# A change to a kernel

A Trainium2 kernel in raw Bass. Each change is traced through the code before it is run; then its result is given, and at the end why.

## The inputs

From the reference program:

~~~python
kernel_name = 'mk_adj_ffn_d1_adj_r2_2ec9cd'
~~~

The reference program's inputs, by name, type and shape:

~~~text
x: float32 [4096, 128]
adj: int32 [4096, 4096]
L0_gnn_inlayer2: float32 [4096, 128]
L0_gnn_W: float32 [128, 128]
L0_gnn_b: float32 [128]
L0_gnn_w1: float32 [128]
L0_gnn_b1: float32 [1]
L0_gnn_w2: float32 [128]
L0_gnn_b2: float32 [1]
L0_ffn_gate_w: float32 [128, 8]
L0_ffn_gate_b: float32 [8]
L0_ffn_W1: float32 [8, 128, 256]
L0_ffn_b1: float32 [8, 256]
L0_ffn_W2: float32 [8, 256, 128]
L0_ffn_b2: float32 [8, 128]
~~~

## The kernel

This version passes the check below. Parts that the changes do not touch are left out, as marked.

~~~python
from contextlib import ExitStack
import concourse.bass as bass
from concourse import mybir
P = 128
ALU = mybir.AluOpType
ACT = mybir.ActivationFunctionType
F32 = mybir.dt.float32
F16 = mybir.dt.float16
U8 = mybir.dt.uint8
U32 = mybir.dt.uint32
I32 = mybir.dt.int32
AX_X = mybir.AxisListType.X
RMAX = bass.bass_isa.ReduceOp.max
SLOPE = 0.01
STEEP = 1.0 - SLOPE
LN_EPS = 1e-5
X_SCALE = 1024.0
W_SCALE = 256.0
C_SCALE = 64.0
ROUND = 2.0 ** 23
C_LIFT = 10.0
Y_LIFT = 8.25
BELOW = 1.0 - 2.0 ** -11
def gnn_moe_kernel(nc, x, adj, in2, gnn_w, gnn_b, gnn_w1, gnn_b1, gnn_w2, gnn_b2,
                   gate_w, gate_b, W1, b1, W2, b2, sorted_x, choice_y, out):
    N, D = x.shape
    E, _, H = W1.shape
    NK = N // P
    ST = 512
    NS = N // ST
    TS = ST // P
    Q = 4
    QJ = N // Q
    NB = QJ // P
    PR = 128
    NP = ST // PR
    PS_ = PR // 32
    SLOTS = 8
    STEPS = 8
    CR = 5
    FC = H // P
    LAG = 2
    RW = D + 4
    TW = 256
    TP = TW // P
    XR = 12
    YR = 12
    HR = 3
    HRD = 3
    GR = 3
    HEAD = 6
    CH = 4
    GROUP = ((0, CH * TS), (CH * TS, HEAD * TS), (HEAD * TS, HEAD * TS + TS), (HEAD * TS + TS, NK))
    NT = (2 * HEAD * ST + E * (TW - 1)) // TW
    STEPS_D = [(s, e) for s in range(HEAD, NS) for e in range(E)]
    ND = len(STEPS_D)
    NT1 = CH * ST * 2 // TW + E - 1
    FIRST = 6
    AIDED = 5
    ITEMS = [("dense", j) for j in range(FIRST)] + [("tile", t) for t in range(NT)] + [("dense", j) for j in range(FIRST, ND)]
    assert D == P and NS % 2 == 0 and FC == 2 and SLOTS == 2 * NP and TP == 2
    assert sorted_x.shape == (NT * TW, RW) and choice_y.shape == (2 * N + YR * TP * P, D)
    with ExitStack() as ctx:
        def sb(name, shape, dt=F32):
            return ctx.enter_context(nc.sbuf_tensor(name, shape, dt))
        def sem(name):
            return ctx.enter_context(nc.semaphore(name))
        bank = ctx.enter_context(nc.psum_tensor("bank", [P, 8, 512], F32))
        maskT = sb("maskT", [P, 2, ST // 32, NB, 32, 4], U8)
        mask = sb("mask", [P, SLOTS, PS_, QJ], U8)
        g_row = sb("g_row", [P, N])
        Y = sb("Y", [P, NK, D])
        x2 = sb("x2", [P, NK, D])
        share1 = sb("share1", [P, N])
        rows = sb("rows", [P, NK, RW])
        share3 = sb("share3", [P, N])
        c = sb("c", [P, CR, ST])
        w1h = sb("w1h", [P, E, H], F16)
        w1l = sb("w1l", [P, E, H], F16)
        w2hl = sb("w2hl", [P, E * FC, 2, D], F16)
        r_word = sb("r_word", [P, NK])
        halves_of = lambda w: w.bitcast(F16).rearrange("p (n v) -> p n v", v=2)
        g_hi, g_lo = (halves_of(g_row[:])[:, :, v] for v in (1, 0))
        r_hi, r_lo = (halves_of(r_word[:])[:, :, v] for v in (1, 0))
        c_hi, c_lo = (c[:].bitcast(F16).rearrange("p r (n v) -> p r n v", v=2)[:, :, :, v] for v in (1, 0))
        y_hi, y_lo = (Y[:].bitcast(F16)[:, :, v * D:v * D + D] for v in range(2))
# ... lines 87 to 126 left out
        all_rows = sb("all_rows", [P, D])
        oT = sb("oT", [P, ST])
        empty = sb("empty", [P, ST], F16)
        steep_e = sb("steep_e", [P, 1])
        all_h = sb("all_h", [P, D + 1], F16)
# ... lines 132 to 139 left out
        xs = sb("xs", [P, TS, D])
        xT = sb("xT", [P, 2, ST], F16)
        g_raw = [w[:].rearrange("p t d -> p (t d)") for w in (xs, xn2)]
        gate_sb = sb("gate_sb", [P, E])
# ... lines 144 to 160 left out
        def carve(words):
            at[0] += words
            return hid[:, at[0] - words:at[0]]
# ... lines 164 to 166 left out
        xtT = carve(2 * TW).bitcast(F16).rearrange("p (r v t) -> p r v t", r=2, v=2)
        hd = carve(GR * FC * ST).rearrange("p (r f t) -> p r f t", r=GR, f=FC)
        hw = HR * FC * TW // 2
        h = g_row[:, 0:2 * FC * TW].rearrange("p (r f t) -> p r f t", r=2, f=FC)
        hh, hl = (g_row[:, 2 * FC * TW + v * hw:2 * FC * TW + (v + 1) * hw].bitcast(F16).rearrange(
            "p (r f t) -> p r f t", r=HR, f=FC) for v in range(2))
        y_sb = Y[:].rearrange("p k d -> p (k d)")[:, 0:YR * TP * D].rearrange("p (r s d) -> p r s d", r=YR, s=TP)
        at32 = maskT[:].rearrange("p a b c d e -> p (a b c d e)").bitcast(F32)
        hdw = HRD * FC * ST // 2
        hdh, hdl = (at32[:, v * hdw:(v + 1) * hdw].bitcast(F16).rearrange("p (r f t) -> p r f t", r=HRD, f=FC) for v in range(2))
        yin = [w.rearrange("p (v t d) -> p v t d", v=2, t=TS) for w in
               [at32[:, 2 * hdw + 2 * ST * i:2 * hdw + 2 * ST * i + 2 * ST] for i in range(5)]
               + [Y[:].rearrange("p k d -> p (k d)")[:, YR * TP * D:YR * TP * D + 2 * ST]]]
        gr = share1[:, :]
        lg = gr[:, 0:256].rearrange("p (n e) -> p n e", e=E)
# ... lines 182 to 208 left out
        fill = share3[:, 0:YR * TP * RW].rearrange("p (n w) -> p n w", w=RW)
        xTd = [share3[:, w:w + ST].bitcast(F16).rearrange("p (v t) -> p v t", v=2) for w in (YR * TP * RW, 0, ST)]
        xT_of = lambda s: xT[:] if s < HEAD else xTd[s - HEAD]
        b2_raw = gr[0:1, 3072:3072 + E * D]
        b2_low = share3[0:1, YR * TP * RW:YR * TP * RW + E * D // 2].bitcast(F16)
# ... lines 214 to 222 left out
        adj_in = [sem(f"adj_in{i}") for i in range(2)]
        adj_part = [sem(f"adj_part{i}") for i in range(8)]
        pool_const = sem("pool_const")
        pool_step = sem("pool_step")
        dve_const = sem("dve_const")
        brep_done = sem("brep_done")
        gc_done = sem("gc_done")
        S_step = sem("S_step")
        b2_in = sem("b2_in")
        b2_hi = sem("b2_hi")
        b2_lo = sem("b2_lo")
        b2_split = sem("b2_split")
        ranks_const = sem("ranks_const")
        fill_made = sem("fill_made")
        filled = sem("filled")
        g_copied = sem("g_copied")
        in2t_ready = sem("in2t_ready")
        in2t_act = sem("in2t_act")
        fcol_made = sem("fcol_made")
        pmax_ready = sem("pmax_ready")
        amax_ready = sem("amax_ready")
        bias_ready = sem("bias_ready")
        f1row_ready = sem("f1row_ready")
        grow_ready = sem("grow_ready")
        ru_exp = sem("ru_exp")
        mv1_ready = sem("mv1_ready")
        sd1_ready = sem("sd1_ready")
        nmrs_ready = sem("nmrs_ready")
        rs1_ready = sem("rs1_ready")
        S_ready = sem("S_ready")
        xin_made = sem("xin_made")
        all_ready = sem("all_ready")
        yf_made = sem("yf_made")
        yh_made = sem("yh_made")
        yl_first = sem("yl_first")
        yl_made = sem("yl_made")
        ghi_made = sem("ghi_made")
        glo_first = sem("glo_first")
        glo_made = sem("glo_made")
        w_step = sem("w_step")
        wsplit = sem("wsplit")
        gate_split = sem("gate_split")
        whi_made = sem("whi_made")
        b1_ready = sem("b1_ready")
        b1_copied = sem("b1_copied")
        dve_step = sem("dve_step")
        turned = sem("turned")
        c_ready = sem("c_ready")
        c_used = sem("c_used")
        oT_copied = sem("oT_copied")
        n_ready = sem("n_ready")
        post_step = sem("post_step")
        empty_ready = sem("empty_ready")
        mv2_ready = sem("mv2_ready")
        sd2_ready = sem("sd2_ready")
        rinv_ready = sem("rinv_ready")
        att_ready = sem("att_ready")
        xs_ready = sem("xs_ready")
        xn2_ready = sem("xn2_ready")
        xt_ready = sem("xt_ready")
        x2_kept = sem("x2_kept")
        nmr_ready = sem("nmr_ready")
        lgp_ready = sem("lgp_ready")
        lg_kept = sem("lg_kept")
        xld_ready = sem("xld_ready")
        xtok_ready = sem("xtok_ready")
        xtc_ready = sem("xtc_ready")
        lgd_ready = sem("lgd_ready")
        pr_ready = sem("pr_ready")
        sel_ready = sem("sel_ready")
        rank_ready = sem("rank_ready")
        slot_ready = sem("slot_ready")
        cw_ready = sem("cw_ready")
        expert_ready = sem("expert_ready")
        ids_moved = sem("ids_moved")
        sorted_in = [sem(f"sorted_in{v}") for v in range(2)]
        xt_in = [sem(f"xt_in{i}") for i in range(XR)]
        turned_x = sem("turned_x")
        xtT_ready = sem("xtT_ready")
        h_ready = sem("h_ready")
        gelu_done = sem("gelu_done")
        hh_done = sem("hh_done")
        hl_done = sem("hl_done")
        ffn2_done = sem("ffn2_done")
        y_done = sem("y_done")
        y_out = [sem(f"y_out{i}") for i in range(YR)]
        dh_ready = sem("dh_ready")
        dgelu_done = sem("dgelu_done")
        dhigh_done = sem("dhigh_done")
        dlow_done = sem("dlow_done")
        d2_done = sem("d2_done")
        dadded = sem("dadded")
        yin_in = [sem(f"yin_in{i}") for i in range(HEAD)]
        first_added = sem("first_added")
        out_added = sem("out_added")
        late_added = sem("late_added")
        late_out = sem("late_out")
        out_done = sem("out_done")
        def need(eng, s, v):
            if not (isinstance(v, int) and v <= 0):
                eng.wait_ge(s, v)
        def by_chunk(t):
            return t.rearrange("(q b a e) d -> q a b e d", q=Q, b=NB, a=32, e=4)
        dst_k = lambda t, q: t[32 * q:32 * q + 32].rearrange("a (b e) d -> a b (e d)", e=4)
        by_k = lambda t: t.rearrange("(p k) d -> p k d", p=P)
        adj_v = adj.rearrange("(t s i) (q j) -> t q i s j", s=ST // 32, i=32, q=Q)
        out_v = out.rearrange("(n t p) d -> n p t d", t=TS, p=P)
        sums = bank[:, 5:8:2, :].rearrange("p b (t c) -> p b t c", c=256)
        ROWS = (1, 2, 5, 6, 7, 4)
        AHEAD = 8
        TURN = (0, 1, 2, 5)
        HB = (2, 4)
        TX = 3
        EARLY = 2
        YB = (6, 1)
        HD = ((2, 3), (4, 0))
        CHOOSE = 12
        block = ctx.enter_context(nc.Block())
        @block.sync
        def _(sp):
            half = NK // 2
            sp.dma_start(W_sb[:], gnn_w).then_inc(small_in, 16)
            for v, src in enumerate((gnn_w1, gnn_w2)):
                sp.dma_start(w_col[:, v:v + 1], src.rearrange("(p a) -> p a", a=1)).then_inc(small_in, 16)
            for n in range(2):
                part = slice(n * half, (n + 1) * half)
                sp.dma_start(in2_j[:, part], by_k(in2)[:, part]).then_inc(in2_in[n], 16)
            sp.wait_ge(f1row_ready, NB)
            sp.dma_start(x2[:], x.rearrange("(n p) d -> p n d", p=P)).then_inc(xn_in, 16)
            sp.wait_ge(c_used, NK)
            sp.wait_ge(yh_made, NK // 4)
            sp.wait_ge(S_ready, 1)
            sp.wait_ge(adj_in[0], 64)
            sp.dma_start(w1raw, W1.rearrange("e d f -> d e f")).then_inc(w_in, 16)
            sp.dma_start(w2raw, W2.rearrange("e (c f) d -> f (e c) d", c=FC)).then_inc(w_in, 16)
            sp.dma_start(b2_raw, b2.rearrange("(a e) d -> a (e d)", a=1)).then_inc(b2_in, 16)
            sp.wait_ge(b2_lo, 1)
            sp.dma_start(b2hl[1:2], b2_low).then_inc(b2_split, 16)
            sp.wait_ge(fill_made, 1)
            sorted_p = sorted_x.rearrange("(n p) w -> p n w", p=P)
            for n0 in range(0, NT * TP, YR * TP):
                n1 = min(n0 + YR * TP, NT * TP)
                sp.dma_start(sorted_p[:, n0:n1], fill[:, 0:n1 - n0]).then_inc(filled, 16)
            def store_dense(s):
                sp.wait_ge(dadded, (s - HEAD + 1) * E)
                sp.dma_start(out_v[s], x2[:, s * TS:s * TS + TS, :]).then_inc(out_done, 16)
            for t in range(NT):
                if t == 0:
# ... lines 371 to 394 left out
        def _(pool):
# ... lines 396 to 415 left out
            pool.tensor_scalar(upper[:], lower[:], -1.0, 1.0, ALU.mult, ALU.add).then_inc(pool_step, 1)
            def load_adj(s, par):
                need(pool, turned, (s - 1) * NP)
                for q in range(Q):
                    pool.dma_start(mask[32 * q:32 * q + 32, par * NP:par * NP + NP].rearrange("a p s j -> a (p s) j"),
                                   adj_v[s, q]).then_inc(adj_in[par], 16)
            for n in range(2):
                part = slice(n * NB // 2, (n + 1) * NB // 2)
                for q in range(Q):
                    pool.dma_start(dst_k(x_j, q)[:, part],
# ... lines 426 to 434 left out
            def split(raw, hi, lo, done):
                n, splits[0] = splits[0], splits[0] + 1
                pool.tensor_scalar(raw, raw, W_SCALE, None, ALU.mult).then_inc(w_step, 1)
                pool.wait_ge(w_step, 2 * n + 1)
                pool.tensor_copy(hi, raw).then_inc(w_step, 1)
                pool.wait_ge(w_step, 2 * n + 2)
                pool.tensor_tensor(lo, raw, hi, ALU.subtract).then_inc(done, 1)
# ... lines 442 to 459 left out
            for q in range(1, NK // 4):
                pool.wait_ge(yh_made, q + 1)
                pool.tensor_tensor(y_lo[:, 4 * q:4 * q + 4], yf[:, 4 * q:4 * q + 4], y_hi[:, 4 * q:4 * q + 4],
                                   ALU.subtract).then_inc(yl_made, 1)
            for b in range(1, NB):
                pool.wait_ge(ghi_made, b + 1)
                part = slice(ST * b, ST * b + ST)
                pool.tensor_tensor(g_lo[:, part], g_raw[b % 2], g_hi[:, part], ALU.subtract).then_inc(glo_made, 1)
            load_adj(3, 1)
            def place_row(v, n):
                pool.indirect_dma_start(out=sorted_x, out_offset=bass.IndirectOffsetOnAxis(ap=slot_i[:, v, n:n + 1].bitcast(U32), axis=0),
                                        in_=rows[:, n], in_offset=None).then_inc(sorted_in[v], 16)
            def second_ids(r):
                n0, n1 = GROUP[r]
                pool.wait_ge(sorted_in[0], 16 * n1)
                pool.tensor_scalar(row_id[:, n0:n1], row_id[:, n0:n1], float(N), None, ALU.add)
                pool.tensor_copy(share[:, 0, n0:n1], share[:, 1, n0:n1]).then_inc(ids_moved, 1)
                pool.wait_ge(ids_moved, r + 1)
            def place_choice(t):
                pool.wait_ge(y_done, t + 1)
                for i in range(TP):
                    pool.indirect_dma_start(out=choice_y, out_offset=bass.IndirectOffsetOnAxis(ap=xt_id[:, t % XR, i, D:D + 1].bitcast(U32), axis=0),
                                            in_=y_sb[:, t % YR, i], in_offset=None).then_inc(y_out[t % YR], 16)
            def add_own(s):
                part = slice(s * TS, s * TS + TS)
                pool.wait_ge(att_ready, s + 1)
                if s == 0:
                    pool.wait_ge(xn_in, 16)
                pool.tensor_tensor(x2[:, part], x2[:, part], xs[:], ALU.add).then_inc(xs_ready, 1)
            def low_rows(s):
                part = slice(s * TS, s * TS + TS)
                pool.wait_ge(xtok_ready, s + 1)
                pool.tensor_tensor(rows16[:, part, D:2 * D], xn2[:], rows16[:, part, 0:D], ALU.subtract).then_inc(xld_ready, 1)
# ... lines 493 to 530 left out
        def _(act):
            small = [                     (b_col[:], gnn_b.rearrange("(p a) -> p a", a=1)),
                     (gb12[:, 0:1], gnn_b1.rearrange("(p a) -> p a", a=1).partition_broadcast(P)),
                     (gb12[:, 1:2], gnn_b2.rearrange("(p a) -> p a", a=1).partition_broadcast(P)),
                     (gate_sb[:], gate_w), (gateb_sb[:], gate_b.rearrange("(a e) -> a e", a=1).partition_broadcast(P)),
                     (b1_sb[:], b1.rearrange("e (c f) -> (e c) f", c=FC)),
                     ]
            for n, (dst, src) in enumerate(small):
                if len(src.shape) == 3:
                    src = src.rearrange("p a e -> p (a e)")
                act.dma_start(dst, src).then_inc(small_in if n < 1 else late_in, 16)
            act.wait_ge(dve_const, 1)
            in2T_t = in2T.rearrange("d (b e q a1 a0) -> d a0 e q b a1", a0=8, e=4, q=Q, b=NB)
            for b in range(NB):
                act.wait_ge(in2t_ready, b + 1)
                act.activation(in2T_t[:, b], bank[:, TURN[b % 4], :].rearrange("p (e q b a) -> p e q b a", e=4, q=Q, b=NB),
                               ACT.Copy).then_inc(in2t_act, 1)
            act.wait_ge(b1_ready, 1)
            act.activation(b1T[:], bank[:, 3, 0:E * FC], ACT.Copy).then_inc(b1_copied, 1)
            act.wait_ge(mv1_ready, 1)
            act.activation(sd1[:], mv1[:, :, 1], ACT.Sqrt, bias=eps[:]).then_inc(sd1_ready, 1)
            def normed(k0, k1):
                for k in range(k0, k1):
                    act.activation(xin[:, k], x_j[:, k], ACT.Identity, bias=nmrs[:, k:k + 1],
                                   scale=rs1[:, k:k + 1]).then_inc(xin_made, 1)
            act.wait_ge(nmrs_ready, 1)
            normed(0, NK // 2)
            act.wait_ge(bias_ready, 1)
            act.activation(r_col[:], f2_col[:], ACT.Exp, bias=bias_r[:], scale=-STEEP).then_inc(ru_exp, 1)
            act.activation(u_col[:], f2_col[:], ACT.Exp, bias=bias_u[:]).then_inc(ru_exp, 1)
            def g_part(b):
                act.wait_ge(f1row_ready, b + 1)
                if b == 2:
                    act.wait_ge(glo_first, 1)
                need(act, glo_made, b - 2)
                act.activation(g_raw[b % 2], bank[:, ROWS[b % len(ROWS)], :],
                               ACT.Exp, bias=bias_g[:], scale=STEEP).then_inc(grow_ready, 1)
                act.wait_ge(grow_ready, b + 1)
                act.activation(g_hi[:, ST * b:ST * b + ST], g_raw[b % 2], ACT.Copy, scale=BELOW).then_inc(ghi_made, 1)
            g_part(0)
            normed(NK // 2, NK)
            def post_a(s, par):
                act.wait_ge(c_used, s * NK + NK)
                act.activation(oT[:], bank[:, par, :], ACT.Copy).then_inc(oT_copied, 1)
                need(act, n_ready, s)
                act.activation(empty[:], bank[:, par, :], ACT.Relu, bias=ident[:, D - 1:D], scale=steep_e[:]).then_inc(empty_ready, 1)
            def post_b(s):
                if s < AIDED:
                    act.wait_ge(rinv_ready, s + 1)
                    need(act, xs_ready, s)
                    for t in range(TS):
                        ins = act.activation(xs[:, t], sums[:, t // 2, t % 2, 0:D], ACT.Identity, scale=rinv[:, t:t + 1])
                    ins.then_inc(att_ready, 1)
                    return
                act.wait_ge(xs_ready, s + 1)
                act.activation(x2[:, bass.ds(s * TS, TS), :], xs[:], ACT.Copy).then_inc(x2_kept, 1)
            def post_std(s):
                act.wait_ge(mv2_ready, s + 1)
                act.activation(sd2[:], mv2[:, :, 1], ACT.Sqrt, bias=eps2[:], scale=X_SCALE ** -2).then_inc(sd2_ready, 1)
            def post_c(s):
                if AIDED <= s < NS - 1:
                    act.wait_ge(x2_kept, s - AIDED + 1)
                need(act, xld_ready, s)
                act.wait_ge(nmr_ready, s + 1)
                for t in range(TS):
                    own = x2[:, s * TS + t] if s < AIDED else xs[:, t]
                    ins = act.activation(xn2[:, t], own, ACT.Identity, bias=nmr[:, t:t + 1], scale=rs2[:, t:t + 1])
                ins.then_inc(xn2_ready, 1)
                act.wait_ge(xn2_ready, s + 1)
                act.activation(rows16[:, s * TS:s * TS + TS, 0:D], xn2[:], ACT.Copy).then_inc(xtok_ready, 1)
            def post_d(s):
                act.wait_ge(xt_ready, s + 1)
                if s == HEAD:
                    act.wait_ge(b2_split, 16)
                if s == HEAD + 1:
                    act.wait_ge(filled, 48)
                act.activation(xT_of(s).rearrange("p v t -> p (v t)"), bank[:, 5, :].bitcast(F16), ACT.Copy).then_inc(xtc_ready, 1)
            def route_exp(r):
                n0, n1 = GROUP[r]
                act.wait_ge(lgd_ready, r + 1)
                act.activation(pr[:, n0:n1], lg[:, n0:n1], ACT.Exp).then_inc(pr_ready, 1)
            def gelu_dense(j):
                e = STEPS_D[j][1]
                for f in range(FC):
                    act.wait_ge(dh_ready, FC * j + f + 1)
                    need(act, dlow_done, j + 1 - GR)
                    act.activation(hd[:, j % GR, f], bank[:, HD[ITEMS.index(("dense", j)) % 2][f], :], ACT.Gelu,
                                   bias=b1T[:, FC * e + f:FC * e + f + 1], scale=1.0 / (X_SCALE * W_SCALE)).then_inc(dgelu_done, 1)
            def high_dense(j):
                act.wait_ge(dgelu_done, FC * (j + 1))
                need(act, d2_done, j + 1 - HRD)
                act.activation(hdh[:, j % HRD], hd[:, j % GR], ACT.Copy, scale=C_SCALE).then_inc(dhigh_done, 1)
            def supertile(s, first=False, last=False):
                par = s % 2
                for p in range(STEPS):
                    if first:
                        for k in range(AHEAD + 4 * p, min(AHEAD + 4 * p + 4, NK)):
                            act.activation(yf[:, k, 0:D - 1], x_j[:, k, 0:D - 1], ACT.Identity, bias=nmru[:, k:k + 1],
                                           scale=ru[:, k:k + 1]).then_inc(yf_made, 1)
                            if k % 4 == 3:
                                act.wait_ge(yf_made, k + 1 - AHEAD)
                                act.activation(y_hi[:, k - 3:k + 1], yf[:, k - 3:k + 1], ACT.Copy).then_inc(yh_made, 1)
                    if p == 0 and s in (CH + 1, HEAD + 1):
                        route_exp((s - CH - 1) // 2)
                    if p == 0 and not first:
                        post_a(s - 1, 1 - par)
                    if p == 2 and not first:
                        post_b(s - 1)
                    if p == 3 and not first:
                        post_std(s - 1)
                    if p == 4 and not first:
                        post_c(s - 1)
                    if p == 5 and not first:
                        post_d(s - 1)
                    if p == 6 and s == NS - 1:
                        act.wait_ge(turned, NS * NP)
                        act.wait_ge(c_ready, s * NK)
                        for j in range(EARLY):
                            gelu_dense(j)
                            high_dense(j)
                        route_exp(2)
                    if p == 1 and s == 2:
                        act.wait_ge(w_in, 32)
                        act.activation(w1h[:], w1raw, ACT.Copy, scale=W_SCALE).then_inc(whi_made, 1)
                        act.activation(w2hl[:, :, 0, :], w2raw, ACT.Copy, scale=W_SCALE).then_inc(whi_made, 1)
                        act.wait_ge(b2_in, 16)
                        act.activation(b2hl[0:1], b2_raw, ACT.Copy, scale=W_SCALE).then_inc(b2_hi, 1)
            act.wait_ge(yh_made, AHEAD // 4)
            supertile(0, first=True)
            for b in range(1, NB):
                g_part(b)
            for s in range(1, NS):
                supertile(s)
            post_a(NS - 1, 1)
            experts = []
            def copy_x(t):
                act.wait_ge(turned_x, t + 1)
                need(act, h_ready, t - 1)
                act.activation(xtT[:, t % 2].rearrange("p v t -> p (v t)"), bank[:, TX, 0:TW].bitcast(F16),
                               ACT.Copy).then_inc(xtT_ready, 1)
            def gelu(t):
                act.wait_ge(h_ready, t + 1)
                need(act, hl_done, t - 1)
                for f in range(FC):
                    ins = act.activation(h[:, t % 2, f], bank[:, HB[(FIRST + t) % 2], TW * f:TW * f + TW], ACT.Gelu,
                                         bias=b1T[:, bass.ds(experts[t] * FC + f, 1)], scale=1.0 / (X_SCALE * W_SCALE))
                ins.then_inc(gelu_done, 1)
            for i, (kind, m) in enumerate(ITEMS):
                if i < EARLY:
                    continue
                if (kind, m) == ("tile", 0):
                    act.wait_ge(expert_ready, 1)
                    copy_x(0)
                if kind == "tile":
                    experts.append(act.value_load(expert[0:1, m:m + 1], min_val=0, max_val=E - 1))
                    if m + 1 < NT:
                        copy_x(m + 1)
                    gelu(m)
                else:
                    gelu_dense(m)
                if i > EARLY and ITEMS[i - 1][0] == "dense":
                    high_dense(ITEMS[i - 1][1])
                if i == 3:
                    post_std(NS - 1)
                if i == 4:
                    post_c(NS - 1)
                if i == 7:
                    post_d(NS - 1)
                if i == CHOOSE:
                    route_exp(3)
            high_dense(ND - 1)
        @block.vector
        def _(dve):
            steps = [0, 0]
            def link(ins):
                steps[0] += 1
                ins.then_inc(dve_step, 1)
                dve.wait_ge(dve_step, steps[0])
# ... lines 709 to 722 left out
            mask32 = mask[:].rearrange("p r s j -> p r (s j)").bitcast(U32)
            def turn(n, p, par):
                if isinstance(n, int) and n == 0:
                    dve.wait_ge(adj_part[par * NP + p], 64)
                else:
                    dve.wait_ge(adj_in[par], 64 * n)
                dve.transpose(at32v[:, par, PS_ * p:PS_ * p + PS_, :].rearrange("p s w -> p (s w)"),
                              mask32[:, par * NP + p]).then_inc(turned, 1)
            def stats(k0, k1):
                for k in range(k0, k1):
                    ins = dve.bn_stats(st1[:, k], x_j[:, k])
                return ins
# ... lines 735 to 774 left out
            def row_chunk(q):
                for k in range(4 * q, 4 * q + 4):
                    ins = dve.tensor_scalar(yf[:, k, 0:D - 1], x_j[:, k, 0:D - 1], mv1[:, k, 0:1], ru[:, k:k + 1],
                                            ALU.subtract, ALU.mult)
                link(ins)
                dve.tensor_copy(y_hi[:, 4 * q:4 * q + 4], yf[:, 4 * q:4 * q + 4]).then_inc(yh_made, 1)
# ... lines 781 to 783 left out
            dve.wait_ge(ghi_made, 1)
            dve.tensor_tensor(g_lo[:, 0:ST], g_raw[0], g_hi[:, 0:ST], ALU.subtract).then_inc(glo_first, 1)
            row_chunk(1)
            turn(0, 3, 0)
            POST = 3
            def post_a(s):
                dve.wait_ge(n_ready, s + 1)
                if s < NS - 1:
                    ins = dve.reciprocal(rinv[:].rearrange("p (b t) -> p b t", b=2), sums[:, :, :, D])
                else:
                    for b in range(2):
                        ins = dve.reciprocal(rinv[:, 2 * b:2 * b + 2], sums[:, b, :, D])
                ins.then_inc(rinv_ready, 1)
            def post_sum(s):
                dve.wait_ge(rinv_ready, s + 1)
                for t in range(TS):
                    own = x2[:, s * TS + t] if isinstance(s, int) else x2[:, bass.ds(s * TS + t, 1), :].squeeze(1)
                    ins = dve.scalar_tensor_tensor(xs[:, t], sums[:, t // 2, t % 2, 0:D], rinv[:, t:t + 1],
                                                   own, ALU.mult, ALU.add)
                ins.then_inc(xs_ready, 1)
            def post_b(s, n):
                if n == 0:
                    dve.wait_ge(xs_ready, s + 1)
                    for t in range(TS):
                        ins = dve.bn_stats(st2[:, t], x2[:, s * TS + t] if s < AIDED else xs[:, t])
                    ins.then_inc(post_step, 1)
                if n == 1:
                    for t in range(TS):
                        ins = dve.bn_aggr(mv2[:, t], st2[:, t])
                    ins.then_inc(mv2_ready, 1)
                if n == 2:
                    dve.wait_ge(sd2_ready, s + 1)
                    dve.reciprocal(rs2[:], sd2[:]).then_inc(post_step, 1)
                if n == 3:
                    dve.scalar_tensor_tensor(nmr[:], mv2[:, :, 0], -1.0, rs2[:], ALU.mult, ALU.mult).then_inc(nmr_ready, 1)
            def post_c(s):
                part = slice(s * TS, s * TS + TS)
                dve.wait_ge(xtok_ready, s + 1)
                dve.tensor_tensor(rows16[:, part, D:2 * D], xn2[:], rows16[:, part, 0:D], ALU.subtract).then_inc(xld_ready, 1)
            def post_d(s):
                halves = bank[:, 7, 0:2 * TS * E].rearrange("p (t v e) -> p t v e", v=2, e=E)
                dve.wait_ge(lgp_ready, s + 1)
                dve.scalar_tensor_tensor(lgl[:], halves[:, :, 1], 1.0 / (X_SCALE * W_SCALE),
                                         gateb_sb[:].unsqueeze(1).to_broadcast([P, TS, E]),
                                         ALU.mult, ALU.add).then_inc(post_step, 1)
                dve.wait_ge(post_step, s * POST + POST)
                dve.scalar_tensor_tensor(lg[:, s * TS:s * TS + TS, :], halves[:, :, 0], 1.0 / (X_SCALE * W_SCALE),
                                         lgl[:], ALU.mult, ALU.add).then_inc(lg_kept, 1)
            def route_a(r):
                n0, n1 = GROUP[r]
                dve.wait_ge(lg_kept, n1 // TS)
                L = lg[:, n0:n1, :]
                link(dve.tensor_reduce(rowv[:, 0, n0:n1], L, AX_X, ALU.max))
                tt(L, L, rowv[:, 0, n0:n1].unsqueeze(2).to_broadcast([P, n1 - n0, E]), ALU.subtract).then_inc(lgd_ready, 1)
            def route_b(r):
# ... lines 839 to 843 left out
                def mark(ins):
                    steps[0] += 1
                    ins.then_inc(dve_step, 1)
                    return steps[0]
# ... lines 848 to 891 left out
                if r == 1:
                    done = mark(dve.tensor_scalar(added, bank[:, 4, ST - E:ST], 1.0 / TW, 0.5 - 0.5 / TW, ALU.mult, ALU.add))
                    yield
                    dve.wait_ge(dve_step, done)
# ... lines 896 to 919 left out
                    done = mark(dve.scalar_tensor_tensor(place[:, n0:n1, :], over, float(TW), ranks, ALU.mult, ALU.add))
                else:
                    done = mark(dve.tensor_scalar(tcount, bank[:, 4, ST - E:ST], 1.0 / TW, 0.5 - 0.5 / TW, ALU.mult, ALU.add))
                    yield
                    dve.wait_ge(dve_step, done)
# ... lines 925 to 938 left out
                done = mark(tt(picked[:, :, n0:n1, :], sels[:, :, n0:n1, :],
                               place[:, n0:n1, :].unsqueeze(1).to_broadcast([P, 2, g, E]), ALU.mult))
                yield
                dve.wait_ge(dve_step, done)
                done = mark(dve.tensor_reduce(slot[:, :, n0:n1], picked[:, :, n0:n1, :], AX_X, ALU.add))
                yield
                dve.wait_ge(dve_step, done)
                dve.tensor_scalar(slot_i[:, :, n0:n1], slot[:, :, n0:n1], 0.0, None,
                                  ALU.add).then_inc(slot_ready, 1)
                if r == 0:
                    return
                dve.wait_ge(ranks_const, 1)
                numbers = tile_no[:].unsqueeze(2).to_broadcast([1, NT, E])
                yield
                tt(past[:], numbers, tend[0:1].unsqueeze(1).to_broadcast([1, NT, E]), ALU.is_ge)
                done = mark(tt(past2[:], numbers, tend2[0:1].unsqueeze(1).to_broadcast([1, NT, E]), ALU.is_ge))
                yield
                dve.wait_ge(dve_step, done)
                dve.tensor_reduce(tile_e, past, AX_X, ALU.add)
                done = mark(dve.tensor_reduce(tile_e2, past2, AX_X, ALU.add))
                yield
                dve.wait_ge(dve_step, done)
                done = mark(dve.scalar_tensor_tensor(tile_e, past[:, :, E - 1], -float(E), tile_e, ALU.mult, ALU.add))
                yield
                dve.wait_ge(dve_step, done)
                done = mark(tt(tile_e, tile_e, tile_e2, ALU.add))
                yield
                dve.wait_ge(dve_step, done)
                dve.tensor_scalar(expert[:], tile_e, float(E - 1), None, ALU.min).then_inc(expert_ready, 1)
            BN = (12, 13, 17, 18)
            TURNS = (4, 7, 21, 27)
            FIRST_TURNS = (15, 20, 24, 28)
            routers = [route_b(r) for r in range(4)]
            def supertile(s, first=False, last=False):
                par = s % 2
                for k in range(NK):
                    if k == 0:
                        dve.wait_ge(turned, (s + 1) * NP)
                    if k == 0:
                        dve.wait_ge(glo_first, 1)
                        need(dve, glo_made, 0 if first else NB - 1)
                    need(dve, c_used, s * NK + k - CR + 1)
                    if not first and k in (BN[1], BN[3]):
                        dve.wait_ge(post_step, (s - 1) * POST + (1 if k == BN[1] else 2))
                    dve.scalar_tensor_tensor(
                        c[:, (s * NK + k) % CR].rearrange("p (s i) -> p s i", i=32),
                        g_row[:, s * ST:s * ST + ST].rearrange("p (s i) -> p s i", i=32), r_word[:, k:k + 1],
                        at[:, par, :, k // 4, k % 4, :], ALU.max, ALU.mult).then_inc(c_ready, 1)
                    if s == 1 and k == 2:
                        mean_rows()
                    turns = FIRST_TURNS if first else TURNS
                    if k in turns and not last:
                        turn((s + 1) // 2, turns.index(k), 1 - par)
                    if not first and k == (6 if s <= AIDED else 8):
                        post_a(s - 1)
                    if s > AIDED and k == 10:
                        need(dve, x2_kept, s - 1 - AIDED)
                        post_sum(s - 1)
                    if not first and k in BN:
                        post_b(s - 1, BN.index(k))
                    if s > AIDED and k == 23:
                        post_c(s - 1)
                    if not first and k == (31 if s <= AIDED else 30):
                        post_d(s - 1)
                    if s == 2 and 16 <= k < 24:
                        v, q = (k - 16) // 4, k % 4
                        if v == 0:
                            raw, hi, lo = (w.rearrange("p a b -> p (a b)")[:, 512 * q:512 * q + 512] for w in (w1raw, w1h[:], w1l[:]))
                        else:
                            raw, hi, lo = (w[:, 4 * q:4 * q + 4] for w in (w2raw, w2hl[:, :, 0, :], w2hl[:, :, 1, :]))
                        dve.wait_ge(whi_made, v + 1)
                        ins = dve.scalar_tensor_tensor(lo, raw, W_SCALE, hi, ALU.mult, ALU.subtract)
                        if k % 4 == 3:
                            ins.then_inc(wsplit, 1)
                    if s == 2 and k == 26:
                        dve.wait_ge(b2_hi, 1)
                        dve.wait_ge(wsplit, 2)
                        dve.scalar_tensor_tensor(b2_low, b2_raw, W_SCALE, b2hl[0:1], ALU.mult, ALU.subtract).then_inc(b2_lo, 1)
                    if s in (CH + 1, HEAD + 1) and k == 0:
                        route_a((s - CH) // 2)
                    if s == CH + 1 and (2 <= k < 15 or k >= 17):
                        next(routers[0], None)
                    if last and (2 <= k < 9 or 12 <= k < 18):
                        next(routers[1], None)
                        if k != 2:
                            next(routers[1], None)
                    if last and k == NK - 1:
                        route_a(2)
            def mean_rows():
                dve.wait_ge(S_ready, 1)
                dve.wait_ge(pool_const, 1)
                link(dve.tensor_reduce(all_rows[:], bank[:, 3, :].rearrange("p (e d) -> p d e", d=D), AX_X, ALU.add))
                link(dve.tensor_scalar(all_rows[:], all_rows[:], ident[:, D - 1:D], None, ALU.mult))
                link(dve.tensor_copy(all_h[:, 0:D], all_rows[:]))
                dve.tensor_tensor(all_l[:, 0:D], all_rows[:], all_h[:, 0:D], ALU.subtract).then_inc(all_ready, 1)
            for s in range(NS):
                supertile(s, first=(s == 0), last=(s == NS - 1))
            def high(t):
                dve.wait_ge(gelu_done, t + 1)
                need(dve, ffn2_done, t + 1 - HR)
                dve.tensor_scalar(hh[:, t % HR], h[:, t % 2], C_SCALE, None, ALU.mult).then_inc(hh_done, 1)
            def low(t):
                dve.wait_ge(hh_done, t + 1)
                dve.scalar_tensor_tensor(hl[:, t % HR], h[:, t % 2], C_SCALE, hh[:, t % HR], ALU.mult,
                                         ALU.subtract).then_inc(hl_done, 1)
            def evict(t):
                dve.wait_ge(ffn2_done, t + 1)
                need(dve, y_out[t % YR], 16 * TP * (t // YR))
                for i in range(TP):
                    ins = dve.tensor_scalar(y_sb[:, t % YR, i], bank[:, YB[(FIRST + t) % 2], D * i:D * i + D],
                                            xt[:, t % XR, i, D + 1:D + 2], None, ALU.mult)
                ins.then_inc(y_done, 1)
            def low_dense(j):
                dve.wait_ge(dhigh_done, j + 1)
                dve.scalar_tensor_tensor(hdl[:, j % HRD], hd[:, j % GR], C_SCALE, hdh[:, j % HRD], ALU.mult,
                                         ALU.subtract).then_inc(dlow_done, 1)
            def add_dense(j):
                s, e = STEPS_D[j]
                dve.wait_ge(d2_done, j + 1)
                need(dve, dadded, j)
                if j % E == 0:
                    dve.wait_ge(cw_ready, j // E + 1)
                    dve.wait_ge(x2_kept, s + 1 - AIDED)
                for i in range(TS):
                    n = s * TS + i
                    ins = dve.scalar_tensor_tensor(x2[:, n], bank[:, YB[ITEMS.index(("dense", j)) % 2], D * i:D * i + D],
                                                   cw[:, n - HEAD * TS, e:e + 1], x2[:, n], ALU.mult, ALU.add)
                ins.then_inc(dadded, 1)
            def finish(item):
                if item[0] == "tile":
                    evict(item[1])
                else:
                    add_dense(item[1])
            for j in range(EARLY):
# ... lines 1073 to 1116 left out
        def _(pe):
# ... lines 1118 to 1122 left out
            def turn_in2(b):
                pe.wait_ge(in2_in[b // (NB // 2)], 16)
                need(pe, in2t_act, b - 3)
                for e in range(4):
                    ins = pe.transpose(bank[:, TURN[b % 4], P * e:P * e + P], in2_j[:, 4 * b + e], ident[:])
                ins.then_inc(in2t_ready, 1)
            in2T_i = in2T.rearrange("d (b e q a) -> d q b a e", b=NB, e=4, q=Q)
            def f_cols(k):
                return mm(bank[:, 4, 32 + 2 * k:34 + 2 * k], in2T[:, P * k:P * k + P], G12[:, 0:2],
                          start=True, stop=True)
            for b in range(NB):
                turn_in2(b)
            pe.wait_ge(in2t_act, NB)
            pe.wait_ge(g_copied, 1)
            for k in range(NK):
# ... lines 1138 to 1140 left out
            pe.transpose(bank[:, 3, 0:E * FC], b1_sb[:], ident[0:E * FC, 0:E * FC]).then_inc(b1_ready, 1)
            def f1_row(b):
                need(pe, grow_ready, b - len(ROWS) + 1)
                if b == ROWS.index(4):
                    pe.wait_ge(pmax_ready, 1)
                mm(bank[:, ROWS[b % len(ROWS)], :], G12[:, 0:1].to_broadcast([P, P]), in2T_i[:, b // 2, b % 2 * 4:b % 2 * 4 + 4],
                   start=True, stop=True).then_inc(f1row_ready, 1)
            for b in range(len(ROWS)):
                f1_row(b)
            def row_sum(n):
                pe.wait_ge(xin_made, 4 * n + 4)
                return mm(bank[:, 3, :], ones[:], xin[:, 4 * n:4 * n + 4].rearrange("p k d -> p (k d)"),
                          start=(n == 0), stop=(n == NK // 4 - 1))
            def post_a(s):
                pe.wait_ge(all_ready, 1)
                pe.wait_ge(oT_copied, s + 1)
                for t in range(TS):
                    mm(sums[:, t // 2, t % 2, 0:D + 1], oT[:, P * t:P * t + P], back[:, 0:D + 1], start=True, stop=False)
                    if t == 0:
                        pe.wait_ge(empty_ready, s + 1)
                    mm(sums[:, t // 2, t % 2, 0:D + 1], empty[:, P * t:P * t + P], all_h[:], start=False, stop=False)
                    ins = mm(sums[:, t // 2, t % 2, 0:D + 1], empty[:, P * t:P * t + P], all_l[:], start=False, stop=True)
                ins.then_inc(n_ready, 1)
            def post_b(s):
                pe.wait_ge(xld_ready, s + 1)
                dst = bank[:, 5, :].bitcast(F16)
                for v in range(2):
                    for t in range(TS):
                        col = v * ST + P * t
                        ins = pe.transpose(dst[:, col:col + P], rows16[:, s * TS + t, v * D:v * D + D], ident16[:])
                ins.then_inc(xt_ready, 1)
            def post_c(s):
                pe.wait_ge(gate_split, 1)
                pe.wait_ge(xtc_ready, s + 1)
                for t in range(TS):
                    dst = bank[:, 7, 2 * E * t:2 * E * t + 2 * E]
                    mm(dst, xT_of(s)[:, 0, P * t:P * t + P], gate_hl[:], start=True, stop=False)
                    ins = mm(dst[:, 0:E], xT_of(s)[:, 1, P * t:P * t + P], gate_hl[:, 0:E], start=False, stop=True)
                ins.then_inc(lgp_ready, 1)
            def rank(r):
# ... lines 1181 to 1189 left out
                for n in range(n1):
                    ins = mm(bank[:, 4, ST - E:ST], ones16[:], sel16[:, n, :], start=(n == 0), stop=(n == n1 - 1))
                ins.then_inc(rank_ready, 1)
            def gelu_of(item):
                if item[0] == "tile":
                    pe.wait_ge(gelu_done, item[1] + 1)
                else:
                    pe.wait_ge(dgelu_done, FC * (item[1] + 1))
            def added(item):
                if item[0] == "tile":
                    pe.wait_ge(y_done, item[1] + 1)
                else:
                    pe.wait_ge(dadded, item[1] + 1)
            def ffn1_dense(i, j):
                s, e = STEPS_D[j]
                if i >= 2:
                    gelu_of(ITEMS[i - 2])
                for f in range(FC):
                    wh, wl = w1h[:, e, P * f:P * f + P], w1l[:, e, P * f:P * f + P]
                    dst, x = bank[:, HD[i % 2][f], :], xT_of(s)
                    mm(dst, wh, x[:, 0], start=True, stop=False)
                    mm(dst, wh, x[:, 1], start=False, stop=False)
                    mm(dst, wl, x[:, 0], start=False, stop=True).then_inc(dh_ready, 1)
            def supertile(s, first=False, last=False):
                par = s % 2
                for k in range(NK):
                    if first and k == 0:
                        pe.wait_ge(yl_first, 1)
                    if first and k % 4 == 0:
                        need(pe, yl_made, k // 4)
                    pe.wait_ge(c_ready, s * NK + k + 1)
                    hi, lo = (w[:, (s * NK + k) % CR] for w in (c_hi, c_lo))
                    mm(bank[:, par, :], y_hi[:, k], hi, start=(k == 0), stop=False)
                    mm(bank[:, par, :], y_hi[:, k], lo, start=False, stop=False)
                    mm(bank[:, par, :], y_lo[:, k], hi, start=False, stop=(k == NK - 1)).then_inc(c_used, 1)
                    if first and 4 <= k < 8:
                        ins = row_sum(k)
                        if k == 7:
                            ins.then_inc(S_ready, 1)
                    if first and k in (17, 19):
                        f1_row((k - 5) // 2)
                    aided = s <= AIDED
                    if not first and k == (3 if aided else 4):
                        post_a(s - 1)
                    if not first and k == (25 if aided else 24):
                        post_b(s - 1)
                    if not first and k == (28 if aided else 27):
                        post_c(s - 1)
                    if last and k == 28:
                        pe.wait_ge(wsplit, 2)
                        pe.wait_ge(slot_ready, 2)
                        pe.wait_ge(xtc_ready, HEAD + 1)
                        ffn1_dense(0, 0)
                    if last and k == 30:
                        ffn1_dense(1, 1)
                    if s == CH + 1 and k == 15:
                        rank(0)
                    if last and k == 9:
                        rank(1)
            pe.wait_ge(b1_copied, 1)
            for n in range(4):
                row_sum(n)
            for s in range(NS):
                supertile(s, first=(s == 0), last=(s == NS - 1))
            pe.wait_ge(wsplit, 2)
            pe.wait_ge(b2_split, 16)
            pe.wait_ge(b2_hi, 1)
            experts = []
            def turn_x(t):
                pe.wait_ge(xt_in[t % XR], 16 * (t // XR + 1))
                if t == 0:
                    pe.wait_ge(dgelu_done, FC * (FIRST - 1))
                need(pe, xtT_ready, t)
                dst = bank[:, TX, 0:TW].bitcast(F16)
                for v in range(2):
                    for i in range(TP):
                        col = v * TW + P * i
                        ins = pe.transpose(dst[:, col:col + P], xt16[:, t % XR, i, v * D:v * D + D], ident16[:])
                ins.then_inc(turned_x, 1)
            w1h_, w1l_, w2_, b2_ = (w.rearrange("p a b -> p (a b)") for w in
                                    (w1h[:], w1l[:], w2hl[:].rearrange("p c v d -> p c (v d)"), b2hl[:].unsqueeze(1)))
            def ffn1(i, t):
                e = experts[t]
                pe.wait_ge(xtT_ready, t + 1)
                if i >= 2:
                    gelu_of(ITEMS[i - 2])
                for f in range(FC):
                    dst = bank[:, HB[i % 2], TW * f:TW * f + TW]
                    wh, wl = (w[:, bass.ds(e * H + P * f, P)] for w in (w1h_, w1l_))
                    mm(dst, wh, xtT[:, t % 2, 0], start=(f == 0), stop=False)
                    mm(dst, wh, xtT[:, t % 2, 1], start=False, stop=False)
                    ins = mm(dst, wl, xtT[:, t % 2, 0], start=False, stop=(f == 1))
                ins.then_inc(h_ready, 1)
# ... lines 1283 to 1317 left out
            def second(i):
                kind, m = ITEMS[i]
                if kind == "tile":
                    ffn2(i, m)
                else:
                    ffn2_dense(i, m)
            def next_tile(t):
                if t == 0:
                    pe.wait_ge(expert_ready, 1)
                experts.append(pe.value_load(expert[0:1, t:t + 1], min_val=0, max_val=E - 1))
                turn_x(t)
# ... lines 1329 to 1347 left out
_INS = ["x", "adj", "L0_gnn_inlayer2", "L0_gnn_W", "L0_gnn_b", "L0_gnn_w1", "L0_gnn_b1", "L0_gnn_w2", "L0_gnn_b2",
        "L0_ffn_gate_w", "L0_ffn_gate_b", "L0_ffn_W1", "L0_ffn_b1", "L0_ffn_W2", "L0_ffn_b2"]
def kernel(**inputs):
# ... lines 1351 to 1355 left out
    for name in _INS:
        a = np.ascontiguousarray(inputs[name])
        arrays[f"in_{name}"] = a
        args.append(nc.dram_tensor(f"in_{name}", a.shape, mybir.dt.from_np(a.dtype), kind="ExternalInput").ap())
    n, d = inputs["x"].shape
    sorted_x = nc.dram_tensor("sorted_x", (31 * 256, d + 4), F32, kind="Internal").ap()
    choice_y = nc.dram_tensor("choice_y", (2 * n + 24 * P, d), F32, kind="Internal").ap()
    out = nc.dram_tensor("out", inputs["x"].shape, F32, kind="ExternalOutput").ap()
# ... lines 1364 to 1367 left out
~~~

## The check

Each version is built for the chip and then run in the instruction-level simulator with its race detector on. The run must end, and the outputs must be finite and agree with the reference within bounds. A version can fail by a data race, a semaphore race, a deadlock, NaN or inf, wrong values, a read of memory that it has not written, or a refusal by the build. The simulator fills memory that was never written with NaN and refuses most reads of bytes that still belong to an earlier tile.

## Change 1, to the kernel above

~~~diff
--- before.py
+++ after.py
@@ -259,6 +259,7 @@
         ghi_made = sem("ghi_made")
         glo_first = sem("glo_first")
         glo_made = sem("glo_made")
+        gw_made = sem("gw_made")
         w_step = sem("w_step")
         wsplit = sem("wsplit")
         gate_split = sem("gate_split")
@@ -328,7 +329,8 @@
         adj_v = adj.rearrange("(t s i) (q j) -> t q i s j", s=ST // 32, i=32, q=Q)
         out_v = out.rearrange("(n t p) d -> n p t d", t=TS, p=P)
         sums = bank[:, 5:8:2, :].rearrange("p b (t c) -> p b t c", c=256)
-        ROWS = (1, 2, 5, 6, 7, 4)
+        ROWS = (1, 6, 5, 7, 4)
+        WORDS = (2, 6)
         AHEAD = 8
         TURN = (0, 1, 2, 5)
         HB = (2, 4)
@@ -567,7 +569,14 @@
                                ACT.Exp, bias=bias_g[:], scale=STEEP).then_inc(grow_ready, 1)
                 act.wait_ge(grow_ready, b + 1)
                 act.activation(g_hi[:, ST * b:ST * b + ST], g_raw[b % 2], ACT.Copy, scale=BELOW).then_inc(ghi_made, 1)
+            def g_words(s):
+                if s == 0:
+                    act.wait_ge(glo_first, 1)
+                need(act, glo_made, s)
+                need(act, c_ready, (s - 1) * NK)
+                act.activation(bank[:, WORDS[s % 2], :], g_row[:, ST * s:ST * s + ST], ACT.Copy).then_inc(gw_made, 1)
             g_part(0)
+            g_words(0)
             normed(NK // 2, NK)
             def post_a(s, par):
                 act.wait_ge(c_used, s * NK + NK)
@@ -630,6 +639,10 @@
                             if k % 4 == 3:
                                 act.wait_ge(yf_made, k + 1 - AHEAD)
                                 act.activation(y_hi[:, k - 3:k + 1], yf[:, k - 3:k + 1], ACT.Copy).then_inc(yh_made, 1)
+                    if first and p in (2, 4):
+                        g_part(p // 2)
+                    if p == STEPS - 1 and 1 <= s < NS - 1:
+                        g_words(s + 1)
                     if p == 0 and s in (CH + 1, HEAD + 1):
                         route_exp((s - CH - 1) // 2)
                     if p == 0 and not first:
@@ -657,8 +670,9 @@
                         act.activation(b2hl[0:1], b2_raw, ACT.Copy, scale=W_SCALE).then_inc(b2_hi, 1)
             act.wait_ge(yh_made, AHEAD // 4)
             supertile(0, first=True)
-            for b in range(1, NB):
+            for b in range(3, NB):
                 g_part(b)
+            g_words(1)
             for s in range(1, NS):
                 supertile(s)
             post_a(NS - 1, 1)
@@ -975,14 +989,13 @@
                     if k == 0:
                         dve.wait_ge(turned, (s + 1) * NP)
                     if k == 0:
-                        dve.wait_ge(glo_first, 1)
-                        need(dve, glo_made, 0 if first else NB - 1)
+                        dve.wait_ge(gw_made, s + 1)
                     need(dve, c_used, s * NK + k - CR + 1)
                     if not first and k in (BN[1], BN[3]):
                         dve.wait_ge(post_step, (s - 1) * POST + (1 if k == BN[1] else 2))
                     dve.scalar_tensor_tensor(
                         c[:, (s * NK + k) % CR].rearrange("p (s i) -> p s i", i=32),
-                        g_row[:, s * ST:s * ST + ST].rearrange("p (s i) -> p s i", i=32), r_word[:, k:k + 1],
+                        bank[:, WORDS[par], :].rearrange("p (s i) -> p s i", i=32), r_word[:, k:k + 1],
                         at[:, par, :, k // 4, k % 4, :], ALU.max, ALU.mult).then_inc(c_ready, 1)
                     if s == 1 and k == 2:
                         mean_rows()
@@ -1226,8 +1239,8 @@
                         ins = row_sum(k)
                         if k == 7:
                             ins.then_inc(S_ready, 1)
-                    if first and k in (17, 19):
-                        f1_row((k - 5) // 2)
+                    if first and k in (16, 27, 30):
+                        f1_row({16: 5, 27: 6, 30: 7}[k])
                     aided = s <= AIDED
                     if not first and k == (3 if aided else 4):
                         post_a(s - 1)
~~~

### Trace

1. Hunks in order.
 - New semaphore `gw_made`.
 - `ROWS` goes from six banks to `(1, 6, 5, 7, 4)`; new `WORDS = (2, 6)`.
 - New ACT function `g_words(s)` copies `g_row[:, ST*s:ST*s+ST]` into `bank[:, WORDS[s % 2], :]`; `g_words(0)` follows `g_part(0)`.
 - ACT supertile: `g_part(1)` and `g_part(2)` run at p = 2 and 4 of supertile 0, and `g_words(s + 1)` at p = 7 for s from 1 to NS-2.
 - The ACT tail loop runs b from 3, followed by `g_words(1)`.
 - DVE supertile: the waits on `glo_first` and `glo_made` become `gw_made >= s + 1`; in0 becomes the PSUM bank.
 - PE: `f1_row` 5, 6, 7 at k = 16, 27, 30.

2. Sizes. `TS` = 4. `xTd` has three entries for s - HEAD and `GROUP` ends at NK beyond HEAD*TS+TS, which with even NS gives NS = 8, N = 4096, NK = 32, and QJ = 1024 gives NB = 8. So `g_row` has eight 512-word parts, one per supertile.

3. Is the new DVE operand legal? `bank[:, WORDS[par], :]` is fp32, one 2 KiB bank, viewed as 16 x 32 like the output. The other tensor input `at` and the scalar `r_word` are in SBUF. The Trainium skill's PSUM page allows VectorE one PSUM tensor input. The ACT write is a 4-byte dtype, also allowed. The Copy multiplies a normal fp32 word by one, which keeps its bits; the DVE `max` already takes the same word as fp32. This place is sound.

4. Row banks. Before supertile 0, `f1_row(0..4)` fill banks 1, 6, 5, 7, 4. `f1_row(4)` meets `ROWS.index(4)` = 4 and waits for `pmax_ready`, as bank 4 requires.
 `f1_row(5)` goes to bank 1 and needs `grow_ready >= 1`, the read by `g_part(0)`. `f1_row(6)` goes to bank 6 and needs 2. `f1_row(7)` goes to bank 5 and needs 3. The values 2 and 3 come from `g_part(1)` and `g_part(2)` at p = 2 and 4. Each reuse follows its read.

5. Could PE and ACT block each other there? `g_part(1)` waits `f1row_ready >= 2`, given before supertile 0. `g_part(2)` waits `f1row_ready >= 3` and `glo_first >= 1`, with `need(glo_made, 0)` empty. ACT supertile 0 waits on no `c_ready` or `c_used`. After it, `g_part(5)` waits for the row given at PE k = 16; rows 6 and 7 come at k = 27 and 30 while DVE supertile 0 needs only `gw_made >= 1`. Pool's y_lo loop needs `yh_made` up to 8, all given by DVE and ACT supertile 0. No cycle.

6. Contents of the word banks. `g_words(0)` waits `glo_first`, which follows `ghi_made` 1. `g_words(s)` waits `glo_made >= s`; Pool gives the s-th for b = s after `ghi_made >= s + 1`, so both halves are in place. Reuse: `g_words(2)` overwrites bank 2 after `c_ready >= 32`, all of supertile 0; `g_words(3)` overwrites bank 6 after 64; `g_words(7)` waits for 192, all of supertile 5. `g_words(1)` overwrites bank 6 after `g_part(6)` read it, and that ACT stream waited on `grow_ready >= 7`. Right in each case.

7. Bank 2 and 6 against PE. Bank 2 in `TURN` was read by ACT itself before. `HD[0]` uses bank 2 in `ffn1_dense(0, 0)` at k = 28 of supertile 7, after `c_ready` 253, past supertile 6's last read. `YB` bank 6 belongs to `ffn2` and `ffn2_dense`, whose lines are partly left out; the printed PE supertile 7 waits for `c_ready` 256. Bank 1 of supertile 1 starts after `c_ready` 33, hence after `gw_made` 2 and after `g_part(5)`. `sums` banks 5 and 7 start after `oT_copied` 1, after all row reads.

8. Waits removed: DVE at s >= 1 had `need(dve, glo_made, NB - 1)`, that is `glo_made >= 7`. What else did it order? Pool's loop reads `g_raw[b % 2]`:
 `pool.tensor_tensor(g_lo[:, part], g_raw[b % 2], g_hi[:, part], ALU.subtract).then_inc(glo_made, 1)`, and `g_raw` is `xs` and `xn2`. For b = 6 it reads all of `xs`; for b = 7 all of `xn2`.

9. Next writer of `xs` after `g_part(6)`: ACT `post_b(0)` at s = 1, p = 2, since 0 < AIDED. It does `wait_ge(rinv_ready, 1)`, an empty `need(act, xs_ready, 0)`, then `activation(xs[:, t], sums...)`. Formerly `rinv_ready` 1 came from DVE `post_a(0)` at k = 6 of supertile 1, behind `glo_made >= 7`, so Pool's reads were over.

10. Does another chain remain?
 - DVE supertile 1 now waits `gw_made >= 2`. `g_words(1)` waits `glo_made >= 1`, and the preceding `g_part(7)` waits `glo_made >= 5`. That covers Pool's reads for b up to 5 only; b = 6 and 7 need 6 and 7.
 - `n_ready` 1 comes from PE `post_a(0)`, which waits `all_ready`, `oT_copied`, `empty_ready`. `all_ready` comes from `mean_rows`, waiting `S_ready` and `pool_const`. None follows Pool's b = 6.
 - DVE turns in supertile 1 at k = 4 wait `adj_in[0] >= 64`, the load for s = 2. The load for s = 3, `load_adj(3, 1)`, is what stands directly after the glo loop, and it raises `adj_in[1]`, first needed in supertile 2.
 - PE's `yl_made` wait is before the glo loop in Pool order.
 - `g_words(6)` and `g_words(7)` do wait for 6 and 7, but in supertiles 5 and 6, far too late.
 So nothing orders Pool's read of `xs` for b = 6 with ACT's write of `xs` in `post_b(0)`.

11. Now `xn2`: ACT `post_c(0)` at p = 4 waits `nmr_ready` 1 and an empty `need(act, xld_ready, 0)`. The former depends on `xs_ready` 1. Pool's `add_own(0)` gives `xs_ready` 1, and Pool issues it after the glo loop. The Trainium skill's GPSIMD page says consecutive Pool instructions are not a barrier between the Q7 cores, but each core finishes its share of one before it starts the next, and an instruction completes only when all eight cores are done, so a wait for `add_own(0)` covers Pool's read for b = 7. This second pair is therefore ordered through `xs_ready` 1 and `nmr_ready` 1, and the `xs` pair is the clear one, as no Pool instruction stands in its chain.

12. Weighing. In time Pool's b = 6 subtraction probably ends well before ACT's write, so values would come out right. The order is nevertheless absent, and a detector that asks for an ordering chain should report it in supertile 1. The banks, contents, legality and progress all hold. The forecast is a data race on `xs` between Pool's last `g_lo` reads and ACT `post_b(0)`, caused by dropping `glo_made >= NB - 1` from DVE.

Verdict before the run: it fails with a data race (chance of passing: 12 in 100).

### Result

The version failed with a data race.

~~~text
RaceCondition: Single-core race (core 0)
WRITE(xs) without proper synchronization with prior op READ(xs) which is Pool instruction #99, but this WRITE is only synchronized with Pool instructions through #98.
Prior Instruction I-298 :  PL TensorTensor wait:S[ghi_made]>=7 out=[dt.float16@g_row_set+6144:[[8192, 128], [2, 512]]] in=[dt.float32@xs_set:[[512, 128], [1, 512]], dt.float16@g_row_set+6145:[[8192, 128], [2, 512]]] op=AluOpType.subtract  update:S[glo_made]++1
Current Instruction I-885 : ACT Activation wait:S[rinv_ready]>=1 out=[dt.float32@xs_set:[[512, 128], [1, 128]]] in=[dt.float32@bank_set+2560:[[4096, 128], [1, 128]], 0, dt.float32@rinv_set:[[4, 128], [1, 1]], 0] func=ActivationFunctionType.Identity 
~~~

## Trying a fix

Steps 9 and 10 found this: Pool #99 is the b = 6 read of `xs`, I-885 is `post_b(0)`, and #98 is b = 5, reached through `glo_made >= 5`. ACT must wait for `NB - 1` before `xs`; stream order then covers `xn2` (step 11) too.

~~~diff
--- before.py
+++ after.py
@@ -586,4 +586,6 @@
             def post_b(s):
                 if s < AIDED:
+                    if s == 0:
+                        act.wait_ge(glo_made, NB - 1)
                     act.wait_ge(rinv_ready, s + 1)
                     need(act, xs_ready, s)
~~~

The loop over b from 1 to 7 raises `glo_made` to exactly 7, so the wait follows both last reads of `g_raw`. All eight `ghi_made` increments precede it on ACT, so no cycle appears. The later `post_c(0)` write of `xn2` is covered by ACT order. The remaining risk is a second fault in later supertiles or in the left-out expert lines that share banks 2 and 6; the printed waits order those, so a pass is likely. Chance of passing: 86 in 100.

The patched version passed the check.

The pass confirms the fault and its cure: all seven subtractions now end before ACT writes `xs`. The patched version was not run on a chip. It gives up only the overlap of `post_b(0)` with Pool's last subtractions; DVE's early start stays. "ACT must wait for `NB - 1` before `xs`" is too strong: a count of 6 covers the last read of `xs`, and the wait may also stand on DVE before it gives `rinv_ready` 1, as the old wait did. That printed waits order bank 6's expert use is partly a guess, as `ffn2` is left out.

## Why change 1 failed

The deciding rule follows from the engines' separate streams: a wait orders its waiter, and whatever waits on that in turn, behind only the increments that it counts and what those follow. In the passing kernel `need(dve, glo_made, 0 if first else NB - 1)` opened DVE supertile 1, so every later signal from DVE, `rinv_ready` included, carried all seven of Pool's reads to ACT.

The Trainium skill's architecture page says engines synchronize only through semaphores, so a chip has the same hole: a late Pool would take attention values into `g_lo`. The failing version was not run on a chip.

The trace in hindsight. The cause was the real one. Steps 8 to 10 decided it. Step 11 says that no Pool instruction stands in the `xs` chain, while step 10's own `glo_made` count of 5 puts the subtractions for b = 1 to 5 in it; none from b = 6 on is there. The message's `g_row_set` row of 8192 halves confirms step 2's N = 4096, which was inferred. Step 7 on bank 6 rested on partly left-out `ffn2` lines; the patched version's pass supports it in the simulator. The second pair, on `xn2`, is not reported; `xs_ready` 1 orders it through DVE, and the patched version covers it by the same wait for 7 too.

To carry over. When a wait is moved or replaced because its visible operand changed, list every buffer that the counted instructions read or write, aliases such as `g_raw` included, and check that each later writer of a buffer they read, and each later user of one they write, still has a chain that reaches the last such instruction on that buffer.
